# A change to a kernel

A Trainium2 kernel in raw Bass. Each change is traced through the code before it is run; then its result is given, and at the end why.

## The kernel

This version passes the check below. Parts that the changes do not touch are left out, as marked.

~~~python
from contextlib import ExitStack
import numpy as np
import concourse.bass as bass
from concourse import mybir
F32 = mybir.dt.float32
BF16 = mybir.dt.bfloat16
F32R = mybir.dt.float32r
I32 = mybir.dt.int32
ALU = mybir.AluOpType
ACT = mybir.ActivationFunctionType
AX = mybir.AxisListType
P = 128
CTX = 2048
KT_N = CTX // P
BANK = 512
NB = CTX // BANK
H = 16
E = 8
LEAVES = 256
# ... lines 20 to 34 stand in the diff
        ("l2f_gb", E), ("l3x_g", P), ("conf_b", E), ("wealth", E)]
W_A = [("l0x", 4 * P), ("l0a_q", P), ("l0a_k", P), ("l0a_v", P), ("l0a_o", P),
       ("l0f_q", 64), ("l0f_k", 64), ("l0f_v", 64), ("l0f_o", P), ("l0f_r", E),
# ... lines 38 to 44 stand in the diff
W_C = [("q", P), ("k", P), ("v", P), ("m1", 32), ("m2", H), ("p", P), ("fc", 4 * P), ("cp", 4 * P), ("conf", E)]
# ... lines 46 to 53 stand in the diff
    return sum(n for _, n in pack)
class Steps:
    def __init__(self, sem):
        self.sem, self.order, self.value, self.taken = sem, [], {}, 0
    def plan(self, *names):
        for n in names:
            assert n not in self.value, n
            self.order.append(n)
            self.value[n] = len(self.order)
    def at(self, name):
        return self.value[name]
    def now(self, name):
        assert self.order[self.taken] == name, (self.order[self.taken], name)
        self.taken += 1
        return 1
def build(nc, dram, out, scratch, dbg=None):
    ctx = ExitStack()
    with ctx:
        def sb(name, shape, dt=F32):
            return ctx.enter_context(nc.sbuf_tensor(name, shape, dt))
        def sem(name):
            return ctx.enter_context(nc.semaphore(name))
# ... lines 76 to 82 stand in the diff
        keysT = sb("keysT", [P, CTX])
        values_t = sb("values", [P, CTX + 32])
        probs = sb("probs", [P, 2, CTX])
        probsT = sb("probsT", [P, 4, BANK])
        xs = sb("xs", [P, 2, P])
        xb = sb("xb", [P, P])
        xn = sb("xn", [P, P])
        xnT = sb("xnT", [P, P])
        tA = sb("tA", [P, P])
        tB = sb("tB", [P, P])
# ... lines 93 to 96 left out
        tG = sb("tG", [P, P])
        st = sb("st", [P, 6])
        mv = sb("mv", [P, 4])
# ... lines 100 to 106 stand in the diff
        small3 = sb("small3", [P, 64])
        small4 = sb("small4", [P, 64])
        seen = sb("seen", [P, 4])
        nmax = sb("nmax", [P, H])
# ... lines 111 to 122 stand in the diff
            base = rows_t if n == "rows" else tiles[n]
            o = 0
            for name, w in pack:
                at[name if n != "w_a" else "w_" + name] = base[:, o:o + w]
                o += w
        def inside(base, pack):
            o = base
            for name, w in PACKS[pack]:
# ... lines 131 to 142 stand in the diff
        sbq = sb("sbq", [P, CTX])
        def over(name, shape, offset):
# ... lines 145 to 151 left out
        w_vo = region[:, 2 * REG + 3 * CTX:3 * REG]
        b2rows = sbq[:, 8 * P:]
        ident = at["ident"]
# ... lines 155 to 162 stand in the diff
        linked = {"v": 0, "a": 0, "g": 0}
        def vl(dve, ins):
            linked["v"] += 1
            ins.then_inc(v_link, 1)
            dve.wait_ge(v_link, linked["v"])
# ... lines 168 to 181 left out
        def mm(o, lhsT, rhs, start=True, stop=True):
            return nc.tensor.matmul(o, lhsT, rhs, start=start, stop=stop)
        def tr(o, i, n=P):
            return nc.tensor.transpose(o, i, ident[0:n, 0:n])
        def bc(ap, axis, shape):
            return ap.unsqueeze(axis).broadcast_to(shape)
        x_at = {n: i % 2 for i, n in enumerate(STAGES)}
        def stack_keys(sp, tag, high):
            sp.wait_ge(A.sem, A.at((tag, "k", 3)))
            sp.wait_ge(G.sem, G.at((tag, "low")))
# ... lines 192 to 199 left out
        def load(name, dst, src):
            load_n[name] = load_n.get(name, 0) + 16
            nc.sync.dma_start(dst, src).then_inc(loads[name], 16)
        def loaded(eng, name):
            eng.wait_ge(loads[name], {"node": 32, "keys_l1x": 19 * 16, "keys_l2x": 256}.get(name, 16))
        @on("sp")
        def _(sp):
            load("x", xs[:, 0, :], dram["x"])
            load("first", tiles["first"][:, :], dram["first"])
            load("mask", keysT[96:97, :].bitcast(I32), dram["mask"])
            load("cols", tiles["cols"][:, :], dram["cols"])
            load("ctxT", ctxT[:, :], dram["ctxT"])
            load("rows", rows_t[:, :], dram["rows"].partition_broadcast(P))
            load("ctx", values, dram["ctx"])
            load("w_a", tiles["w_a"][:, :], dram["w_a"])
# ... lines 215 to 240 stand in the diff
            hankel = bass.AP(scratch.tensor, 0, [[1, P], [255, H], [1, P]])
            load("bias", biases.rearrange("p (h t) -> p h t", h=H), hankel)
            sp.wait_ge(V.sem, V.at("l2x.o"))
            load("ctx2", values[:, :, 0:P], dram["ctx"])
            load("l2f_b2", b2rows, dram["l2f_b2"].partition_broadcast(P))
            sp.wait_ge(V.sem, V.at("l2f.x"))
            load("w_l3f", region[:, 0:REG], dram["w_l3f"])
            sp.wait_ge(T.sem, T.at(("l3x", "w", H - 1)))
# ... lines 249 to 252 left out
        def norm_vector(dve, tag, src, eps=EPS):
# ... lines 254 to 256 left out
            dve.wait_ge(G.sem, G.at(tag + ".rstd"))
            nc.vector.tensor_scalar(xn[:, :], src, mv[:, 0:1], mv[:, 3:4], ALU.subtract,
                                    ALU.mult).then_inc(V.sem, V.now(tag + ".xn"))
        def norm_gpsimd(pool, tag):
            pool.wait_ge(V.sem, V.at(tag + ".var"))
            nc.gpsimd.tensor_tensor(mv[:, 3:4], mv[:, 2:3], half[:, 0:1], ALU.pow).then_inc(G.sem, G.now(tag + ".rstd"))
# ... lines 263 to 265 left out
        def turn_tensor(pe, tag, src, ready, bank=7, n=P):
            pe.wait_ge(V.sem, V.at(ready))
            tr(ps[0:n, bank, 0:P], src, P).then_inc(T.sem, T.now(tag + ".turned"))
        def turn_vector(dve, tag, dst, bank=7, n=P):
            dve.wait_ge(T.sem, T.at(tag + ".turned"))
# ... lines 271 to 281 left out
        def end_vector(dve, tag, src, base, ready):
            dve.wait_ge(T.sem, T.at(ready))
            nc.vector.tensor_tensor(xs[:, 1 - x_at[tag], :], src, base, ALU.add).then_inc(V.sem, V.now(tag + ".x"))
# ... lines 285 to 364 left out
        def ctx_vector(dve, tag, nh, scale, after=None):
# ... lines 366 to 380 left out
        def ctx_scalar(act, tag, nh, scale):
            for g in range(nh):
# ... lines 383 to 385 left out
                for half in range(2):
                    o = half * 2 * BANK
                    nc.scalar.activation(probs[:, g % 2, o:o + 2 * BANK],
                                         ps[:, 2 * half:2 * half + 2, :].rearrange("p a b -> p (a b)"), ACT.Exp,
                                         bias=nmax[:, g:g + 1], scale=scale,
# ... lines 391 to 407 left out
        def self_tensor(pe, tag, n, hd, qT, kbd, first=None):
# ... lines 409 to 459 left out
            vl(dve, nc.vector.tensor_tensor(small2[:, :], small2[:, :], at["before"], ALU.mult))
# ... lines 461 to 473 left out
        def moe_tensor(pe, tag, w_in, w_gate, w_out, xT, per, midway=None):
            ng = tag_groups[tag]
            def made(g):
# ... lines 477 to 501 left out
        def moe_scalar(act, tag, func, bias):
            for g in range(tag_groups[tag]):
# ... lines 504 to 509 left out
                else:
                    if g >= 2:
                        act.wait_ge(T.sem, T.at((tag, "o", g - 2)))
                    for j in range(4):
                        m = nc.scalar.activation(probs[:, 1, o + j * P:o + (j + 1) * P], ps[:, g % 2, j * P:(j + 1) * P],
                                                 func, bias=bias[:, 4 * g + j:4 * g + j + 1])
# ... lines 516 to 531 left out
            nc.gpsimd.memset(vaug[:, 0:H * 9], 1.0).then_inc(G.sem, G.now("const"))
        def hidden_vector(dve):
# ... lines 534 to 540 left out
            nc.vector.tensor_scalar(keys_r["l1x"][96:97, 0, :], z, seen[96:97, 1:2], HIDDEN, ALU.mult,
                                    ALU.mult).then_inc(V.sem, V.now("mask.row"))
        ramped, steps = probs[0:4, 0, 0:64], probs[0:64, 0, 64:64 + H]
        def distance_tensor(pe, i):
            if i == 1:
                loaded(pe, "const")
                mm(ps[0:4, 5, 256:320], at["w_coeff"][0:64, :], at["ramp"][0:64, :]).then_inc(T.sem, T.now("d.1"))
# ... lines 548 to 551 left out
            else:
                mm(ps[0:H, 7, 128:128 + 255], steps, at["dist"][0:64, :]).then_inc(T.sem, T.now("d.3"))
# ... lines 554 to 558 left out
        def l0x():
# ... lines 560 to 580 left out
            def _(pe):
# ... lines 582 to 592 left out
                tr(ps[0:1, 7, 0:P], s[:, 2:3]).then_inc(T.sem, T.now("l0x.row"))
# ... lines 594 to 598 left out
                mm(ps[:, 5, 0:P], tB[:, :], ident).then_inc(T.sem, T.now("l0x.rd"))
# ... lines 600 to 606 left out
            def _(dve):
                loaded(dve, "x")
                dve.wait_ge(G.sem, G.at("const"))
# ... lines 610 to 617 left out
                nc.vector.tensor_tensor_reduce(tC[:, :], xn[:, :], at["w1"], 1.0, 0.0, ALU.mult, ALU.add, s[:, 0:1])
# ... lines 619 to 651 left out
            def _(pool):
                norm_gpsimd(pool, tag)
# ... lines 654 to 660 stand in the diff
            start_plan(tag)
            T.plan("d.2", "l0a.qkv", "mask.any", "d.3")
            V.plan("d.2", "l0a.v", "mask", "l0a.q", "l0a.k", "d.3")
# ... lines 664 to 671 left out
            def _(pe):
# ... lines 673 to 677 left out
                m.then_inc(T.sem, T.now("l0a.qkv"))
                mm(ps[:, 5, 300:301], one[96:97, :], seen[96:97, 1:2]).then_inc(T.sem, T.now("mask.any"))
# ... lines 680 to 682 left out
                mm(ps[:, 3, 0:P], tB[:, :], tC[:, :]).then_inc(T.sem, T.now("l0a.kv"))
# ... lines 684 to 698 left out
            def _(dve):
# ... lines 700 to 703 left out
                dve.wait_ge(T.sem, T.at("l0a.qkv"))
                nc.vector.tensor_tensor(tC[:, :], ps[:, 2, 0:P], at["l0a_bv"], ALU.add).then_inc(V.sem, V.now("l0a.v"))
                dve.wait_ge(T.sem, T.at("mask.any"))
                vl(dve, nc.vector.tensor_copy(seen[:, 2:3], ps[:, 5, 300:301]))
                nc.vector.tensor_scalar(seen[:, 0:1], seen[:, 2:3], float(1.0 / np.sqrt(P)), None, ALU.mult)
                nc.vector.tensor_scalar(seen[:, 3:4], seen[:, 2:3], float(-1.0 / np.sqrt(P)), None,
                                        ALU.mult).then_inc(V.sem, V.now("mask"))
# ... lines 711 to 723 left out
        def l0f():
# ... lines 725 to 743 left out
            def _(pe):
                keys_tensor(pe, "l1x", at["w_l1x_k"], (0, 1, 2, 3))
                start_tensor(pe, tag)
                pe.wait_ge(V.sem, V.at("l0f.xn.T"))
                mm(ps[0:64, 4, 0:P], at["w_l0f_q"], xnT[:, :])
                mm(ps[0:64, 5, 0:P], at["w_l0f_k"], xnT[:, :])
                mm(ps[:, 6, 0:64], xnT[:, :], at["w_l0f_v"]).then_inc(T.sem, T.now("l0f.qkv"))
                values_tensor(pe, "l1x", at["w_l1x_v"], (0, 1, 2, 3), tuple(("k", b) for b in range(4)))
                pe.wait_ge(V.sem, V.at("l0f.qkv"))
                pe.wait_ge(A.sem, A.at(("l1x", "v", 3)))
                self_tensor(pe, tag, 64, 4, tC, probs[:, 0, :])
                pe.wait_ge(V.sem, V.at("l0f.o.T"))
                mm(ps[:, 7, 0:P], tB[0:64, :], at["w_l0f_o"][0:64, :]).then_inc(T.sem, T.now("l0f.mla"))
                turn_tensor(pe, "l0f.mla", tC[:, :], "l0f.mla", 6)
                pe.wait_ge(V.sem, V.at("l0f.mla.T"))
                mm(ps[:, 7, 0:E], tD[:, :], at["w_l0f_r"]).then_inc(T.sem, T.now("l0f.route"))
# ... lines 760 to 762 left out
            def _(dve):
                dve.wait_ge(V.sem, V.at("l0a.x"))
                start_vector(dve, tag, None)
                dve.wait_ge(T.sem, T.at("l0f.qkv"))
# ... lines 767 to 829 left out
        def keys_plan(tag):
            T.plan(*((tag, "kp", b) for b in range(NB)))
            A.plan(*((tag, "k", b) for b in range(NB)))
        def keys_tensor(pe, tag, wk, banks):
            for b in range(NB):
                mm(ps[:, banks[b], :], wk, ctxT[:, b * BANK:(b + 1) * BANK]).then_inc(T.sem, T.now((tag, "kp", b)))
        def keys_scalar(act, tag, bias, banks, high):
            for b in range(NB):
                act.wait_ge(T.sem, T.at((tag, "kp", b)))
                for o in (keysT[:, b * BANK:(b + 1) * BANK], high[:, b * BANK:(b + 1) * BANK].bitcast(F32R)):
                    if bias is None:
                        m = nc.scalar.copy(o, ps[:, banks[b], :])
                    else:
                        m = nc.scalar.activation(o, ps[:, banks[b], :], ACT.Identity, bias=bias)
                m.then_inc(A.sem, A.now((tag, "k", b)))
        def keys_gpsimd(pool, tag, high):
            pool.wait_ge(A.sem, A.at((tag, "k", NB - 1)))
            nc.gpsimd.tensor_tensor(keysT[:, :], keysT[:, :], high[:, :], ALU.subtract).then_inc(G.sem, G.now((tag, "low")))
        def values_plan(tag):
            T.plan(*((tag, "vp", b) for b in range(4)))
            A.plan(*((tag, "v", b) for b in range(4)))
        def values_tensor(pe, tag, wv, banks, after):
            for b in range(4):
                if after[b] is not None:
                    pe.wait_ge(A.sem, A.at((tag,) + after[b]))
                for j in range(4):
                    t = 4 * b + j
                    m = mm(ps[:, banks[b], j * P:(j + 1) * P], ctxT[:, t * P:(t + 1) * P], wv)
                m.then_inc(T.sem, T.now((tag, "vp", b)))
        def values_scalar(act, tag, banks):
            for b in range(4):
                act.wait_ge(T.sem, T.at((tag, "vp", b)))
                nc.scalar.copy(values_t[:, b * BANK:(b + 1) * BANK], ps[:, banks[b], :]).then_inc(
                    A.sem, A.now((tag, "v", b)))
        def cross(tag, before, w, scale, masked, q_bias, v_bias, o_bias, pack):
# ... lines 865 to 884 left out
            def _(pe):
# ... lines 886 to 918 left out
                mm(ps[:, 4, 0:P], tB[:, :], w("o")).then_inc(T.sem, T.now(tag + ".y"))
            @on("dve")
            def _(dve):
# ... lines 922 to 927 left out
                low = hi[32:64, :]
# ... lines 929 to 942 left out
                def gather(dve, n):
                    dve.wait_ge(T.sem, T.at((tag, "pv", 4 * n + 3, 3)))
                    nc.vector.tensor_copy(keysT[:, n * BANK:(n + 1) * BANK], ps[:, 6 + n % 2, :]).then_inc(
# ... lines 946 to 948 left out
                nc.vector.tensor_copy(tA[:, :].rearrange("p (h w) -> p h w", h=H),
                                      bc(small[:, 16:32], 2, [P, H, 8])).then_inc(V.sem, V.now(tag + ".rd"))
# ... lines 951 to 962 left out
            def _(act):
                act.wait_ge(T.sem, T.at(tag + ".q"))
                loaded(act, "keys_" + tag)
                if masked:
                    for t in range(4):
                        c = slice(t * P, (t + 1) * P)
                        m = nc.scalar.activation(hi[0:96, c].bitcast(F32R), ps[0:96, 4, c], ACT.Identity,
                                                 bias=q_bias[0:96, t:t + 1])
# ... lines 971 to 975 left out
            def _(pool):
                norm_gpsimd(pool, tag)
                pool.wait_ge(V.sem, V.at(tag + ".qs"))
                for t in range(1, 4):
                    spread(nc.gpsimd, t).then_inc(G.sem, G.now((tag, "q", t)))
        def l1a():
# ... lines 982 to 993 left out
            def _(pe):
# ... lines 995 to 999 left out
                mm(ps[:, 2, 0:P], xnT[:, :], w[:, 2 * P:3 * P]).then_inc(T.sem, T.now("l1a.qkv"))
                pe.wait_ge(V.sem, V.at("l1a.qkv"))
                mm(ps[:, 3, 0:P], tB[:, :], tC[:, :])
                mm(ps[:, 4, 0:P], tB[:, :], one[:, :]).then_inc(T.sem, T.now("l1a.kv"))
                pe.wait_ge(V.sem, V.at("l1a.kv"))
                mm(ps[:, 5, 0:P], tA[:, :], tD[:, :])
                mm(ps[:, 6, 0:P], tA[:, :], tE[:, :]).then_inc(T.sem, T.now("l1a.num"))
                turn_tensor(pe, "l1a.o", tF[:, :], "l1a.o", 7)
                pe.wait_ge(V.sem, V.at("l1a.o.T"))
                mm(ps[:, 0, 0:P], tG[:, :], at["w_l1a_p"]).then_inc(T.sem, T.now("l1a.y"))
            @on("dve")
            def _(dve):
                dve.wait_ge(V.sem, V.at("l1x.x"))
                start_vector(dve, tag, at["l1a_b"])
                dve.wait_ge(T.sem, T.at("l1a.qkv"))
                nc.vector.tensor_scalar(tA[:, :], ps[:, 0, 0:P], 0.0, None, ALU.max)
                nc.vector.tensor_scalar(tB[:, :], ps[:, 1, 0:P], 0.0, None, ALU.max)
                nc.vector.tensor_scalar(tC[:, :], ps[:, 2, 0:P], 0.0, None, ALU.max).then_inc(V.sem, V.now("l1a.qkv"))
# ... lines 1018 to 1024 left out
                turn_vector(dve, "l1a.o", tG, 7)
                end_vector(dve, tag, ps[:, 0, 0:P], xb[:, :], "l1a.y")
            @on("pool")
# ... lines 1028 to 1106 stand in the diff
                i = first + j
                vl(dve, nc.vector.tensor_tensor(probs[:, 0, j * NODES:(j + 1) * NODES], logits(j),
# ... lines 1109 to 1113 left out
            for d in range(1, DEPTH):
                w = 2 ** d
                dst = paths[:, 0:count, :] if d == DEPTH - 1 else \
                    levels[:, d % 2, 0:count * 2 * w].rearrange("p (n k) -> p n k", n=count)
                for j in range(count):
                    m = nc.vector.tensor_tensor(dst[:, j].rearrange("p (k s) -> p k s", s=2),
# ... lines 1120 to 1130 stand in the diff
            tag = "l1f"
            norm_plan("l1f")
            V.plan("l1f.sd")
            G.plan("l1f.sd")
            V.plan("l1f.xx")
            G.plan("l1f.xx")
# ... lines 1137 to 1145 stand in the diff
            A.plan("l1f.p")
            V.plan("l1f.p")
            turn_plan("l1f.p")
            T.plan("l1f.av")
            V.plan("l1f.y")
# ... lines 1151 to 1175 stand in the diff
                pe.wait_ge(V.sem, V.at("l1f.p.T"))
                mm(ps[:, 1, 0:P], tG[:, :], tE[:, :]).then_inc(T.sem, T.now("l1f.av"))
# ... lines 1178 to 1188 stand in the diff
                norm_vector(dve, "l1f", xs[:, x_at[tag], :])
                dve.wait_ge(V.sem, V.at("l1f.xn"))
# ... lines 1191 to 1194 left out
                dve.wait_ge(G.sem, G.at("l1f.sd"))
                nc.vector.tensor_scalar(mv[:, 2:3], mv[:, 3:4], 1e-5, None, ALU.add).then_inc(V.sem, V.now("l1f.xx"))
                dve.wait_ge(G.sem, G.at("l1f.xx"))
                nc.vector.tensor_scalar(tA[:, :], xn[:, :], mv[:, 0:1], mv[:, 3:4], ALU.subtract,
                                        ALU.mult).then_inc(V.sem, V.now("l1f.xh"))
                turn_vector(dve, "l1f.xh", xnT)
# ... lines 1201 to 1209 stand in the diff
                dve.wait_ge(T.sem, T.at("l1f.s"))
                vl(dve, nc.vector.tensor_reduce(s[:, 0:1], ps[:, 0, 0:P], AX.X, ALU.max))
# ... lines 1212 to 1218 left out
                nc.vector.tensor_tensor(tB[:, :], ps[:, 1, 0:P], tA[:, :], ALU.add).then_inc(V.sem, V.now("l1f.y"))
                turn_vector(dve, "l1f.y", xnT, 7)
# ... lines 1221 to 1238 stand in the diff
                pool.wait_ge(V.sem, V.at("l1f.sd"))
# ... lines 1240 to 1246 stand in the diff
            T.plan("l2a.qkv")
            V.plan("l2a.qkv")
            G.plan("l3x.split")
# ... lines 1250 to 1253 left out
            def _(pe):
# ... lines 1255 to 1262 left out
                mm(ps[:, 6, 0:P], xnT[:, :], w[:, 2 * P:3 * P]).then_inc(T.sem, T.now("l2a.qkv"))
                pe.wait_ge(V.sem, V.at("l2a.qkv"))
                self_tensor(pe, tag, P, 8, tC, probs[:, 0, :], True)
                pe.wait_ge(V.sem, V.at("l2a.o.T"))
                mm(ps[:, 7, 0:P], tB[:, :], at["w_b.l2a_o"]).then_inc(T.sem, T.now("l2a.y"))
            @on("dve")
            def _(dve):
                dve.wait_ge(V.sem, V.at("l2x.x"))
                start_vector(dve, tag, None)
                dve.wait_ge(T.sem, T.at("l2a.qkv"))
# ... lines 1273 to 1277 left out
                spread_heads(probs[:, 0, :], tD, at["hm8"], P).then_inc(V.sem, V.now("l2a.qkv"))
# ... lines 1279 to 1284 left out
            def _(pool):
                norm_gpsimd(pool, tag)
                gl(pool, nc.gpsimd.tensor_copy(ctx_hi[:, :], ctxT[:, :]))
                nc.gpsimd.tensor_tensor(ctx_lo[:, :], ctxT[:, :], ctx_hi[:, :].bitcast(F32),
                                        ALU.subtract).then_inc(G.sem, G.now("l3x.split"))
        def l2f():
# ... lines 1291 to 1312 left out
            T.plan("l2f.y")
            V.plan("l2f.x")
# ... lines 1315 to 1320 stand in the diff
                    c = h // 2
                    m = mm(ps[:, 4 + 2 * (h % 2) + c // 4, (c % 4) * P:(c % 4 + 1) * P],
                           at["w_b.l3x_v"][r:r + 64, c * P:(c + 1) * P], at["w_b.l3x_o1"][r:r + 64, c * P:(c + 1) * P])
# ... lines 1324 to 1332 left out
                mm(ps[:, 6, 0:P], xnT[:, :], w[:, 2 * P:3 * P]).then_inc(T.sem, T.now("l2f.qkv"))
                pe.wait_ge(V.sem, V.at("l2f.qkv"))
                self_tensor(pe, tag, P, 8, tC, probs[:, 0, :], True)
                pe.wait_ge(V.sem, V.at("l2f.o.T"))
                mm(ps[:, 7, 0:P], tB[:, :], at["w_b.l2f_p"]).then_inc(T.sem, T.now("l2f.ap"))
                turn_tensor(pe, "l2f2.h", tB[:, :], "l2f2.h", 6)
                pe.wait_ge(V.sem, V.at("l2f2.h.T"))
                mm(ps[:, 7, 0:E], xnT[:, :], at["w_b.l2f_g"]).then_inc(T.sem, T.now("l2f.route"))
                loaded(pe, "w_l2f")
                def rank(pe):
                    pe.wait_ge(V.sem, V.at("l2f.mask"))
# ... lines 1344 to 1350 left out
            def affine(dve, ready, name, dst, scale, bias):
                dve.wait_ge(V.sem, V.at(ready))
                vl(dve, nc.vector.tensor_tensor(dst[:, :], xn[:, :], scale, ALU.mult))
                nc.vector.tensor_tensor(dst[:, :], dst[:, :], bias, ALU.add).then_inc(V.sem, V.now(name))
            @on("dve")
            def _(dve):
# ... lines 1357 to 1364 left out
                dve.wait_ge(T.sem, T.at("l2f.qkv"))
                nc.vector.tensor_scalar(tC[:, :], ps[:, 4, 0:P], at["l2f_bq"], float(8 ** -0.5), ALU.add, ALU.mult)
                vl(dve, nc.vector.tensor_scalar(tD[:, :], ps[:, 5, 0:P], at["l2f_bk"], None, ALU.add))
# ... lines 1368 to 1370 left out
                spread_heads(probs[:, 0, :], tD, at["hm8"], P).then_inc(V.sem, V.now("l2f.qkv"))
                self_vector(dve, tag, P, 8)
                dve.wait_ge(T.sem, T.at("l2f.ap"))
                nc.vector.tensor_tensor(tG[:, :], ps[:, 7, 0:P], xb[:, :], ALU.add).then_inc(V.sem, V.now("l2f.x1"))
# ... lines 1375 to 1381 left out
                nc.vector.tensor_tensor(s[:, 32:40], s[:, 16:24], s[:, 24:32], ALU.mult).then_inc(V.sem, V.now("l2f.mask"))
# ... lines 1383 to 1533 left out
        def l3a():
# ... lines 1535 to 1604 left out
                nc.vector.tensor_scalar(tA[0:32, :], ps[0:32, 6, 0:P], at["l3a_bm1"][0:32, :], 0.0, ALU.add,
                                        ALU.max).then_inc(V.sem, V.now("l3a.m1"))
                nc.vector.tensor_scalar(s[0:H, 0:1], at["l3a_bm2"][0:H, :], -1.0, None,
                                        ALU.mult).then_inc(V.sem, V.now("l3a.nb"))
# ... lines 1609 to 1640 left out
            def _(act):
# ... lines 1642 to 1646 left out
                nc.scalar.activation(tB[0:H, :], ps[0:H, 7, 0:P], ACT.Exp, bias=s[0:H, 0:1],
                                     scale=-1.0).then_inc(A.sem, A.now("l3a.z"))
# ... lines 1649 to 1655 left out
        def l3f():
# ... lines 1657 to 1700 left out
            def _(act):
                act.wait_ge(V.sem, V.at("l3f.conf"))
                nc.scalar.activation(s[:, 8:16], s[:, 0:8], ACT.Exp, scale=-1.0).then_inc(A.sem, A.now("l3f.conf"))
                act.wait_ge(V.sem, V.at("l3f.bm"))
                nc.scalar.activation(s[:, 0:8], s[:, 16:24], ACT.Exp, bias=s[:, 40:41]).then_inc(A.sem, A.now("l3f.w"))
# ... lines 1706 to 1709 left out
        paths = sbq[:, 0:3 * LEAVES].rearrange("p (n k) -> p n k", n=3)
# ... lines 1711 to 1730 left out
        def _(sp):
            sp.wait_ge(V.sem, V.at("l3f.x"))
            nc.sync.dma_start(out, xs[:, 1 - x_at["l3f"], :]).then_inc(stored, 16)
            if dbg is not None:
                sp.wait_ge(dbg_stored, 16 * len(STAGES))
            sp.wait_ge(stored, 16)
# ... lines 1737 to 1769 left out
def constants():
# ... lines 1771 to 1785 left out
    c["before"] = np.tile((e[None, :] < e[:, None]).reshape(1, E * E), (P, 1))
# ... lines 1787 to 1792 left out
    ramp = np.linspace(0.0, 1.0, 64).astype(f)
    lag = r[None, :] - r[:, None]
    c["ramp"] = np.concatenate([np.where(lag >= 0, ramp[np.clip(lag, 0, 63)], 0.0), np.zeros((64, 64))])
# ... lines 1796 to 1801 stand in the diff
    a = {k: np.asarray(v) for k, v in inputs.items()}
    def tall(m):
        n = m.shape[0] // P
        return m.reshape(n, P, -1).transpose(1, 0, 2).reshape(P, -1)
    def col(v, n=P):
        return np.concatenate([v.reshape(-1, 1), np.zeros((P - v.size, 1), v.dtype)]) if v.size < P else v.reshape(-1, P).T
    def pad(m):
        return np.concatenate([m, np.zeros((P - m.shape[0], m.shape[1]), m.dtype)])
    def side(parts, pack):
        got = [np.ascontiguousarray(p).reshape(P, -1) for p in parts]
        assert [g.shape[1] for g in got] == [w for _, w in pack], [(g.shape[1], n, w) for g, (n, w) in zip(got, pack)]
        return np.ascontiguousarray(np.concatenate(got, axis=1))
# ... lines 1814 to 1817 left out
    d["x"] = a["x"].reshape(P, P)
    ctx = a["ctx_1024"].reshape(CTX, P)
# ... lines 1820 to 1830 stand in the diff
            a["L1_attn_proj_bias"], a["L2_xattn_b_o"], a["L2_ffn_ln1_scale"], a["L2_ffn_ln1_bias"], bq[2 * P:],
            a["L2_ffn_b_attnproj"], a["L2_ffn_ln2_scale"], a["L2_ffn_ln2_bias"], a["L2_ffn_b_gate"],
            a["L3_xattn_gamma"], a["L3_ffn_conf_b"], a["L3_ffn_wealth"]]
    assert [r.size for r in rows] == [w for _, w in ROWS]
    d["rows"] = np.concatenate([r.reshape(-1) for r in rows])
    d["w_a"] = side([tall(a["L0_xattn_W_qv"]), a["L0_attn_Wq"], a["L0_attn_Wk"], a["L0_attn_Wv"], a["L0_attn_Wo"],
                     a["L0_ffn_q_w"].reshape(P, H, 8)[:, :, :4], a["L0_ffn_k_w"], a["L0_ffn_v_w"], a["L0_ffn_o_w"], a["L0_ffn_router_w"],
                     fourfold(a["L1_xattn_Wq"].T), a["L1_xattn_Wk"].T, a["L1_xattn_Wv"].T, a["L1_xattn_Wo"].T,
                     a["L1_attn_qkv_weight"].T, a["L1_attn_proj_weight"].T, pad(a["L2_attn_coeffs"][:, :64].T),
                     pad(a["L2_attn_Wpos"].T)], W_A)
# ... lines 1841 to 1851 stand in the diff
                     a["L3_xattn_w_q"], tall(np.ascontiguousarray(wkv[:, :8 * P].T)), tall(np.ascontiguousarray(wkv[:, 8 * P:].T)),
                     tall(a["L3_xattn_w_out1"]), a["L3_xattn_w_out2"]], W_B)
    d["w_c"] = side([a["L3_attn_Wq"].T, a["L3_attn_Wk"].T, a["L3_attn_Wv"].T, a["L3_attn_Wm1"].T,
# ... lines 1855 to 1863 left out
def kernel(**inputs):
# ... lines 1865 to 1868 left out
    dram = {}
    for n, v in arrays.items():
        dram[n] = nc.dram_tensor("in_" + n, v.shape, mybir.dt.from_np(v.dtype), kind="ExternalInput").ap()
# ... lines 1872 to 1877 left out
~~~

## The check

Each version is built for the chip and then run in the instruction-level simulator with its race detector on. The run must end, and the outputs must be finite and agree with the reference within bounds. A version can fail by a data race, a semaphore race, a deadlock, NaN or inf, wrong values, a read of memory that it has not written, or a refusal by the build. The simulator fills memory that was never written with NaN and refuses most reads of bytes that still belong to an earlier tile.

## Change 1, to the kernel above

~~~diff
--- before.py
+++ after.py
@@ -20,15 +20,15 @@
 NODES = LEAVES - 1
 DEPTH = 8
 LW = 16
-CH = LEAVES * LW // P
+LEAF = 2 * LW * P + LW + P
 EPS = 1e-5
 HIDDEN = -2.0 ** 99
 FIRST = [("ident", P)]
 CONST = [("causal", P), ("cos", P), ("sin", P), ("tri", P), ("iota1", P), ("hm8", H),
          ("hm4", H), ("bm8", P), ("bm4", P), ("before", E * E), ("gather", 16), ("flip", P), ("hm32", 4), ("hm32m", 4), ("strip", 2 * P - 8),
-         ("ramp", 64), ("dist", 255)]
+         ("ramp", 64), ("dist", 255), ("leaf", LEAVES)]
 COLS = [("w2", 1), ("w3", 1), ("l0f_qb", 1), ("l0f_kb", 1), ("l0f_b1", 16), ("l1x_bq", 4), ("l1x_bk", 1), ("l1x_bv", 1),
-        ("fff_b1", 4 * CH), ("l2f_bq", 1), ("l2f_bk", 1), ("l2f_bfc", 32), ("l3a_bm1", 1), ("l3a_bm2", 1)]
+        ("l2f_bq", 1), ("l2f_bk", 1), ("l2f_bfc", 32), ("l3a_bm1", 1), ("l3a_bm2", 1)]
 ROWS = [("b_sim", 1), ("w1", P), ("l0x_b", P), ("l0a_bq", P), ("l0a_bk", P), ("l0a_bv", P), ("l0a_bo", P),
         ("l0f_vb", 64), ("l0f_ob", P), ("l0f_rb", E), ("l1x_bo", P), ("l1a_b", P),
         ("l2x_b", P), ("ln1_s", P), ("ln1_b", P), ("l2f_bv", P), ("l2f_ap", P), ("ln2_s", P), ("ln2_b", P),
@@ -38,7 +38,6 @@
        ("l1x_q", 4 * P), ("l1x_k", P), ("l1x_v", P), ("l1x_o", P),
        ("l1a_qkv", 3 * P), ("l1a_p", P), ("coeff", 4), ("wpos", H)]
 W_L0F = [("w1", E * 2 * P), ("w2", E * 2 * P)]
-W_FFF = [("w1", LEAVES * LW), ("w2", LEAVES * LW)]
 W_B = [("l2x_q", 4 * P), ("l2x_k", P), ("l2x_v", P), ("l2x_o", P), ("l2a_qkv", 3 * P), ("l2a_o", P),
        ("l2f_qkv", 3 * P), ("l2f_p", P), ("l2f_g", E), ("l3x_q", 8 * P), ("l3x_k", 8 * P), ("l3x_v", 8 * P),
        ("l3x_o1", 8 * P), ("l3x_o2", P)]
@@ -46,8 +45,7 @@
 W_L2F = [("w1", E * 4 * P), ("w2", E * 4 * P)]
 W_L3F = [("gate", E * 4 * P), ("up", E * 4 * P)]
 W_L3D = [("down", E * 4 * P)]
-PACKS = {"first": FIRST, "const": CONST, "cols": COLS, "w_a": W_A, "w_l0f": W_L0F, "w_q": W_FFF, "w_k": W_FFF, "w_v": W_FFF,
-         "w_f": W_FFF, "w_b": W_B, "w_c": W_C, "w_l2f": W_L2F, "w_l3f": W_L3F, "w_l3d": W_L3D}
+PACKS = {"first": FIRST, "const": CONST, "cols": COLS, "w_a": W_A, "w_l0f": W_L0F, "w_b": W_B, "w_c": W_C, "w_l2f": W_L2F, "w_l3f": W_L3F, "w_l3d": W_L3D}
 STAGES = ("l0x", "l0a", "l0f", "l1x", "l1a", "l1f", "l2x", "l2a", "l2f", "l3x", "l3a", "l3f")
 DEBUG = False
 def width(pack):
@@ -76,7 +74,7 @@
         ps = ctx.enter_context(nc.psum_tensor("banks", [P, 8, BANK], F32))
         tiles = {n: sb("p_" + n, [P, width(PACKS[n])]) for n in ("first", "const", "cols", "w_a")}
         rows_t = sb("p_rows", [P, width(ROWS)])
-        REG = 2 * LEAVES * LW
+        REG = 8192
         region_at = -(-nc.sbuf_base // 32) * 32
         region = sb("region", [P, 3 * REG])
         ctxT = sb("ctxT", [P, CTX])
@@ -100,7 +98,8 @@
         half = sb("half", [P, 2])
         one = sb("one", [P, P])
         identb = sb("identb", [P, P], BF16)
-        picks = sb("picks", [P, 16 * P], BF16)
+        leaf_at = sb("leaf_at", [P, 4])
+        leaf_no = sb("leaf_no", [P, 4], mybir.dt.uint32)
         causalb = sb("causalb", [P, P], BF16)
         small = sb("small", [P, 64])
         small2 = sb("small2", [P, 64])
@@ -111,12 +110,9 @@
         wsum = sb("wsum", [P, 2, H])
         vaug = sb("vaug", [P, H * 9 + 32])
         values = values_t[:, 0:CTX].rearrange("p (t n) -> p t n", n=P)
-        ffb2 = sb("ffb2", [P, 8 * P])
         shared = sb("shared", [P, 16 * P])
         nodew = shared[:, 0:4 * NODES]
         nbias = shared[:, 8 * P:8 * P + 4 * NODES]
-        maskTb = sb("maskTb", [P, 2, P], BF16)
-        maskT = sb("maskT", [P, 2, P])
         U = ps[:, 6, :]
         at = {}
         for n, pack in (*((n, PACKS[n]) for n in tiles), ("rows", ROWS)):
@@ -131,12 +127,12 @@
                 at[pack + "." + name] = region[:, o:o + w]
                 o += w
             return o
-        for i, t in enumerate(("w_q", "w_k", "w_v")):
-            inside(i * REG, t)
-        inside(0, "w_f")
+        leaves = {n: region[:, o:o + LEAF] for n, o in (("q", 0), ("v", LEAF), ("k", 2 * REG), ("f", 0))}
+        w_b_at = 2 * REG - width(W_B) - width(W_C)
+        assert w_b_at >= max(2 * LEAF, REG)
         inside(2 * REG, "w_l0f")
         inside(0, "w_l2f")
-        assert inside(inside(REG, "w_b"), "w_c") <= 2 * REG
+        inside(inside(w_b_at, "w_b"), "w_c")
         inside(0, "w_l3f")
         inside(2 * REG, "w_l3d")
         sbq_at = -(-nc.sbuf_base // 32) * 32
@@ -155,8 +151,8 @@
         T, V, A, G = (Steps(sem(n)) for n in ("tensor_steps", "vector_steps", "scalar_steps", "gpsimd_steps"))
         v_link, a_link, g_link = sem("vector_link"), sem("scalar_link"), sem("gpsimd_link")
         loads = {n: sem("loaded_" + n) for n in
-                 ("x", "first", "const", "cols", "rows", "w_a", "ctxT", "ctx", "mask", "w_l0f", "l0f_b2", "node", "ffb2", "w_q",
-                  "w_k", "w_v", "w_f", "w_b", "w_c", "w_l2f", "l2f_b2", "w_l3f", "w_l3d", "ctx2", "bias", "keys_l1x", "keys_l2x")}
+                 ("x", "first", "const", "cols", "rows", "w_a", "ctxT", "ctx", "mask", "w_l0f", "l0f_b2", "node",
+                  "leaf_q", "leaf_k", "leaf_v", "leaf_f", "w_b", "w_c", "w_l2f", "l2f_b2", "w_l3f", "w_l3d", "ctx2", "bias", "keys_l1x", "keys_l2x")}
         load_n = {}
         stored = sem("stored")
         bias_out = sem("bias_stored")
@@ -215,26 +211,18 @@
             load("const", tiles["const"][:, :], dram["const"])
             load("w_l0f", region[:, 2 * REG:2 * REG + width(W_L0F)], dram["w_l0f"])
             load("l0f_b2", b2rows, dram["l0f_b2"].partition_broadcast(P))
-            load("w_q", region[:, 0:REG], dram["w_q"])
-            load("ffb2", ffb2[:, :], dram["ffb2"])
             sp.wait_ge(V.sem, V.at("d.3"))
             nc.sync.dma_start(scratch, dists[:, :]).then_inc(bias_out, 16)
             stack_keys(sp, "l1x", shared[:, :])
-            sp.wait_ge(V.sem, V.at("l0f.x"))
-            load("w_v", region[:, 2 * REG:3 * REG], dram["w_v"])
             loaded(sp, "keys_l1x")
             load("node", nodew, dram["node"])
             load("node", nbias, dram["nbias"].partition_broadcast(P))
             sp.wait_ge(V.sem, V.at("l1x.o"))
-            load("w_k", region[:, REG:2 * REG], dram["w_k"])
-            sp.wait_ge(T.sem, T.at(("fo", "q", 7)))
-            load("w_f", region[:, 0:REG], dram["w_f"])
-            sp.wait_ge(T.sem, T.at(("fo", "k", 7)))
-            load("w_b", region[:, REG:REG + width(W_B)], dram["w_b"])
-            load("w_c", region[:, REG + width(W_B):REG + width(W_B) + width(W_C)], dram["w_c"])
-            sp.wait_ge(T.sem, T.at(("fo", "v", 7)))
+            load("w_b", region[:, w_b_at:w_b_at + width(W_B)], dram["w_b"])
+            load("w_c", region[:, w_b_at + width(W_B):2 * REG], dram["w_c"])
+            sp.wait_ge(T.sem, T.at(("o", "k")))
             stack_keys(sp, "l2x", probsT[:, :, :].rearrange("p a b -> p (a b)"))
-            sp.wait_ge(T.sem, T.at(("fo", "f", 7)))
+            sp.wait_ge(T.sem, T.at(("o", "f")))
             load("w_l2f", region[:, 0:REG], dram["w_l2f"])
             sp.wait_ge(bias_out, 16)
             sp.wait_ge(V.sem, V.at("l1f.x"))
@@ -654,7 +642,6 @@
                 loaded(pool, "first")
                 loaded(pool, "const")
                 nc.gpsimd.tensor_copy(identb[:, :], ident)
-                nc.gpsimd.tensor_copy(picks[:, :].rearrange("p (k w) -> p k w", w=LW), bc(ident, 2, [P, P, LW]))
                 nc.gpsimd.tensor_copy(causalb[:, :], at["causal"]).then_inc(G.sem, G.now("prelude"))
         def l0a():
             tag = "l0a"
@@ -1028,79 +1015,70 @@
             def _(pool):
                 norm_gpsimd(pool, tag)
         TREES = ("q", "k", "v", "f")
-        def tree_plan(i):
-            n = TREES[i]
-            T.plan(("fm", n))
-            V.plan(("fm", n))
-            for g in range(9):
-                if g < 8:
-                    T.plan(("fa", n, g))
-                    A.plan(("fr", n, g))
-                    V.plan(("fh", n, g))
-                if g:
-                    T.plan(("fo", n, g - 1))
-        def tree_tensor(pe, i, xT, turned):
-            n = TREES[i]
-            loaded(pe, "w_" + n)
-            o = ps[:, 4 + i % 4, 0:P]
-            w1, w2 = at[f"w_{n}.w1"], at[f"w_{n}.w2"]
-            mask = paths[:, i % 3, :]
-            tr(ps[:, 0, 0:P], mask[:, 0:P])
-            tr(ps[:, 0, P:2 * P], mask[:, P:2 * P]).then_inc(T.sem, T.now(("fm", n)))
-            pe.wait_ge(V.sem, V.at(("fm", n)))
-            loaded(pe, "ffb2")
+        def tree_plan(n, func=False):
+            if func:
+                V.plan(("hb", n))
+                A.plan(("hf", n))
+            else:
+                V.plan(("h", n))
+            V.plan(("p", n, 0), ("p", n, 1))
+            A.plan(("p", n, 2), ("p", n, 3))
+            T.plan(("o", n))
+        def tree_gather(pool, n):
+            i = TREES.index(n)
+            load_n["leaf_" + n] = 16
+            nc.gpsimd.indirect_dma_start(leaves[n], None, dram["tree_" + n],
+                                         bass.IndirectOffsetOnAxis(leaf_no[:, i:i + 1], 0)).then_inc(loads["leaf_" + n], 16)
+        def units(n):
+            i = TREES.index(n)
+            return small3[:, LW * i:LW * (i + 1)]
+        def second(n, c):
+            return leaves[n][:, LW * P + 4 * c * P:LW * P + 4 * (c + 1) * P]
+        def tree_tensor(pe, n, turned):
+            o = ps[:, 4 + TREES.index(n), 0:P]
+            for c in range(4):
+                made = A if c >= 2 else V
+                pe.wait_ge(made.sem, made.at(("p", n, c)))
+                for j in range(5 if c == 3 else 4):
+                    w = second(n, c)[:, j * P:(j + 1) * P] if j < 4 else leaves[n][:, LEAF - P:LEAF]
+                    if turned:
+                        m = mm(o, w, ident, c == j == 0, j == 4)
+                    else:
+                        m = mm(o, ident, w, c == j == 0, j == 4)
+            m.then_inc(T.sem, T.now(("o", n)))
+        def tree_vector(dve, n, x, func=False):
+            loaded(dve, "leaf_" + n)
+            h = units(n)
+            w1 = leaves[n]
+            for j in range(LW):
+                w = w1[:, j * P:(j + 1) * P]
+                m = nc.vector.tensor_tensor_reduce(w, x, w, 1.0, 0.0, ALU.mult, ALU.add, h[:, j:j + 1])
+            vl(dve, m)
+            m = nc.vector.tensor_tensor(h, h, w1[:, 2 * LW * P:2 * LW * P + LW], ALU.add)
+            if func:
+                m.then_inc(V.sem, V.now(("hb", n)))
+                dve.wait_ge(A.sem, A.at(("hf", n)))
+            else:
+                vl(dve, m)
+                nc.vector.tensor_scalar(h, h, 0.0, None, ALU.max).then_inc(V.sem, V.now(("h", n)))
+                dve.wait_ge(V.sem, V.at(("h", n)))
             for c in range(2):
-                b2 = ffb2[:, (2 * i + c) * P:(2 * i + c + 1) * P]
-                if turned:
-                    mm(o, b2, maskT[:, c, :], c == 0, False)
-                else:
-                    mm(o, maskT[:, c, :], b2, c == 0, False)
-            for g in range(9):
-                if g < 8:
-                    if g >= 2:
-                        pe.wait_ge(A.sem, A.at(("fr", n, g - 2)))
-                        pe.wait_ge(V.sem, V.at(("fh", n, g - 2)))
-                    for j in range(4):
-                        c = 4 * g + j
-                        mm(ps[:, g % 2, j * P:(j + 1) * P], w1[:, c * P:(c + 1) * P], xT)
-                    for j in range(4):
-                        c = 4 * g + j
-                        pick = picks[:, (c % 16) * P:(c % 16 + 1) * P]
-                        m = mm(ps[:, 2 + g % 2, j * P:(j + 1) * P], pick, maskTb[:, c // 16, :])
-                    m.then_inc(T.sem, T.now(("fa", n, g)))
-                if g:
-                    pe.wait_ge(V.sem, V.at(("fh", n, g - 1)))
-                    for j in range(4):
-                        c = 4 * (g - 1) + j
-                        h = probs[:, 1, (g - 1) % 2 * BANK + j * P:(g - 1) % 2 * BANK + (j + 1) * P]
-                        w = w2[:, c * P:(c + 1) * P]
-                        m = mm(o, w, h, False, c == CH - 1) if turned else mm(o, h, w, False, c == CH - 1)
-                    m.then_inc(T.sem, T.now(("fo", n, g - 1)))
-        def tree_scalar(act, i, func):
-            n = TREES[i]
-            for g in range(8):
-                act.wait_ge(T.sem, T.at(("fa", n, g)))
-                if g >= 2:
-                    act.wait_ge(V.sem, V.at(("fh", n, g - 2)))
-                o = g % 2 * BANK
+                w = second(n, c).rearrange("p (j n) -> p j n", n=P)
+                nc.vector.tensor_tensor(w, w, bc(h[:, 4 * c:4 * c + 4], 2, [P, 4, P]), ALU.mult).then_inc(
+                    V.sem, V.now(("p", n, c)))
+        def tree_scalar(act, n, func=None):
+            h = units(n)
+            if func is None:
+                act.wait_ge(V.sem, V.at(("h", n)))
+            else:
+                act.wait_ge(V.sem, V.at(("hb", n)))
+                nc.scalar.activation(h, h, func).then_inc(A.sem, A.now(("hf", n)))
+                act.wait_ge(A.sem, A.at(("hf", n)))
+            for c in range(2, 4):
                 for j in range(4):
-                    c = 4 * g + j
-                    m = nc.scalar.activation(probs[:, 0, o + j * P:o + (j + 1) * P], ps[:, g % 2, j * P:(j + 1) * P],
-                                             func, bias=at["fff_b1"][:, i * CH + c:i * CH + c + 1])
-                m.then_inc(A.sem, A.now(("fr", n, g)))
-        def tree_vector(dve, i):
-            n = TREES[i]
-            dve.wait_ge(T.sem, T.at(("fm", n)))
-            nc.vector.tensor_copy(maskT[:, :, :].rearrange("p a b -> p (a b)"), ps[:, 0, 0:2 * P])
-            nc.vector.tensor_copy(maskTb[:, :, :].rearrange("p a b -> p (a b)"),
-                                  ps[:, 0, 0:2 * P]).then_inc(V.sem, V.now(("fm", n)))
-            for g in range(8):
-                dve.wait_ge(A.sem, A.at(("fr", n, g)))
-                if g >= 2:
-                    dve.wait_ge(T.sem, T.at(("fo", n, g - 2)))
-                o = g % 2 * BANK
-                nc.vector.tensor_tensor(probs[:, 1, o:o + BANK], probs[:, 0, o:o + BANK], ps[:, 2 + g % 2, :],
-                                        ALU.mult).then_inc(V.sem, V.now(("fh", n, g)))
+                    w = second(n, c)[:, j * P:(j + 1) * P]
+                    m = nc.scalar.activation(w, w, ACT.Copy, scale=h[:, 4 * c + j:4 * c + j + 1])
+                m.then_inc(A.sem, A.now(("p", n, c)))
         def walk_vector(dve, first, count, name):
             ways = probs[:, 1, 0:count * 2 * LEAVES].rearrange("p (n k s) -> p n k s", n=count, s=2)
             for j in range(count):
@@ -1120,11 +1098,14 @@
                                                 bc(cur[:, j], 2, [P, w, 2]), ways[:, j, w - 1:2 * w - 1, :], ALU.mult)
                     if j < count - 1:
                         continue
-                    if d == DEPTH - 1:
-                        m.then_inc(V.sem, V.now(name))
-                    else:
-                        vl(dve, m)
+                    vl(dve, m)
                 cur = dst
+            for j in range(count):
+                m = nc.vector.tensor_tensor_reduce(paths[:, j, :], paths[:, j, :], at["leaf"], 1.0, 0.0, ALU.mult,
+                                                   ALU.add, leaf_at[:, first + j:first + j + 1])
+            vl(dve, m)
+            nc.vector.tensor_copy(leaf_no[:, first:first + count], leaf_at[:, first:first + count]).then_inc(
+                V.sem, V.now(name))
         def logits(j):
             return ps[:, 1 + j // 2, (j % 2) * 256:(j % 2) * 256 + NODES]
         def l1f():
@@ -1137,9 +1118,12 @@
             V.plan("l1f.xh")
             turn_plan("l1f.xh")
             T.plan("l1f.nodes")
+            keys_plan("l2x")
+            values_plan("l2x")
             V.plan("l1f.paths")
-            for i in range(3):
-                tree_plan(i)
+            G.plan(("l2x", "low"))
+            for n in "qkv":
+                tree_plan(n)
             V.plan("l1f.qkv")
             T.plan("l1f.s")
             V.plan("l1f.m")
@@ -1151,25 +1135,24 @@
             turn_plan("l1f.y")
             T.plan("l1f.nodef")
             V.plan("l1f.pathf")
-            keys_plan("l2x")
-            G.plan(("l2x", "low"))
-            values_plan("l2x")
-            tree_plan(3)
+            tree_plan("f", True)
             V.plan("l1f.x")
             s = small4
             @on("pe")
             def _(pe):
-                pe.wait_ge(G.sem, G.at("prelude"))
                 turn_tensor(pe, "l1f.xh", tA[:, :], "l1f.xh")
                 pe.wait_ge(V.sem, V.at("l1f.xh.T"))
                 loaded(pe, "node")
                 for j in range(3):
                     m = mm(logits(j), xnT[:, :], nodew[:, j * NODES:(j + 1) * NODES])
                 m.then_inc(T.sem, T.now("l1f.nodes"))
-                pe.wait_ge(V.sem, V.at("l1f.paths"))
-                tree_tensor(pe, 0, xnT[:, :], True)
-                tree_tensor(pe, 1, xnT[:, :], True)
-                tree_tensor(pe, 2, xnT[:, :], False)
+                loaded(pe, "w_b")
+                keys_tensor(pe, "l2x", at["w_b.l2x_k"], (3, 4, 5, 6))
+                values_tensor(pe, "l2x", at["w_b.l2x_v"], (7, 3, 4, 5), (None, ("k", 0), ("k", 1), ("k", 2)))
+                pe.wait_ge(A.sem, A.at(("l2x", "v", 3)))
+                tree_tensor(pe, "q", True)
+                tree_tensor(pe, "k", True)
+                tree_tensor(pe, "v", False)
                 pe.wait_ge(V.sem, V.at("l1f.qkv"))
                 mm(ps[:, 0, 0:P], tC[:, :], tD[:, :]).then_inc(T.sem, T.now("l1f.s"))
                 turn_tensor(pe, "l1f.p", tF[:, :], "l1f.p", 7)
@@ -1178,11 +1161,7 @@
                 turn_tensor(pe, "l1f.y", tB[:, :], "l1f.y", 7)
                 pe.wait_ge(V.sem, V.at("l1f.y.T"))
                 mm(logits(0), xnT[:, :], nodew[:, 3 * NODES:4 * NODES]).then_inc(T.sem, T.now("l1f.nodef"))
-                loaded(pe, "w_b")
-                keys_tensor(pe, "l2x", at["w_b.l2x_k"], (2, 3, 4, 5))
-                values_tensor(pe, "l2x", at["w_b.l2x_v"], (6, 4, 5, 6), (None, ("k", 2), ("k", 3), ("v", 0)))
-                pe.wait_ge(V.sem, V.at("l1f.pathf"))
-                tree_tensor(pe, 3, xnT[:, :], False)
+                tree_tensor(pe, "f", False)
             @on("dve")
             def _(dve):
                 dve.wait_ge(V.sem, V.at("l1a.x"))
@@ -1201,9 +1180,9 @@
                 loaded(dve, "node")
                 dve.wait_ge(T.sem, T.at("l1f.nodes"))
                 walk_vector(dve, 0, 3, "l1f.paths")
-                for i in range(3):
-                    tree_vector(dve, i)
-                dve.wait_ge(T.sem, T.at(("fo", "v", 7)))
+                for n in "qkv":
+                    tree_vector(dve, n, tA[:, :])
+                dve.wait_ge(T.sem, T.at(("o", "v")))
                 nc.vector.tensor_copy(tC[:, :], ps[:, 4, 0:P])
                 nc.vector.tensor_copy(tD[:, :], ps[:, 5, 0:P])
                 nc.vector.tensor_copy(tE[:, :], ps[:, 6, 0:P]).then_inc(V.sem, V.now("l1f.qkv"))
@@ -1221,18 +1200,18 @@
                 vl(dve, nc.vector.tensor_tensor(xb[:, :], xs[:, x_at[tag], :], tB[:, :], ALU.add))
                 dve.wait_ge(T.sem, T.at("l1f.nodef"))
                 walk_vector(dve, 3, 1, "l1f.pathf")
-                tree_vector(dve, 3)
-                end_vector(dve, tag, ps[:, 7, 0:P], xb[:, :], ("fo", "f", 7))
+                tree_vector(dve, "f", tB[:, :], True)
+                end_vector(dve, tag, ps[:, 7, 0:P], xb[:, :], ("o", "f"))
             @on("act")
             def _(act):
-                for i in range(3):
-                    tree_scalar(act, i, ACT.Relu)
+                keys_scalar(act, "l2x", None, (3, 4, 5, 6), probsT[:, :, :].rearrange("p a b -> p (a b)"))
+                values_scalar(act, "l2x", (7, 3, 4, 5))
+                for n in "qkv":
+                    tree_scalar(act, n)
                 act.wait_ge(V.sem, V.at("l1f.m"))
                 nc.scalar.activation(tF[:, :], ps[:, 0, 0:P], ACT.Exp, bias=s[:, 1:2], scale=float(1.0 / np.sqrt(P)),
                                      accum_out=s[:, 2:3]).then_inc(A.sem, A.now("l1f.p"))
-                keys_scalar(act, "l2x", None, (2, 3, 4, 5), probsT[:, :, :].rearrange("p a b -> p (a b)"))
-                values_scalar(act, "l2x", (6, 4, 5, 6))
-                tree_scalar(act, 3, ACT.Gelu)
+                tree_scalar(act, "f", ACT.Gelu)
             @on("pool")
             def _(pool):
                 norm_gpsimd(pool, "l1f")
@@ -1240,7 +1219,13 @@
                 nc.gpsimd.tensor_tensor(mv[:, 3:4], mv[:, 2:3], half[:, 1:2], ALU.pow).then_inc(G.sem, G.now("l1f.sd"))
                 pool.wait_ge(V.sem, V.at("l1f.xx"))
                 nc.gpsimd.tensor_tensor(mv[:, 3:4], mv[:, 2:3], half[:, 0:1], ALU.pow).then_inc(G.sem, G.now("l1f.xx"))
+                pool.wait_ge(V.sem, V.at("l1f.paths"))
+                for n in "qkv":
+                    tree_gather(pool, n)
                 keys_gpsimd(pool, "l2x", probsT[:, :, :].rearrange("p a b -> p (a b)"))
+                pool.wait_ge(V.sem, V.at("l1f.pathf"))
+                pool.wait_ge(T.sem, T.at(("o", "q")))
+                tree_gather(pool, "f")
         def l2a():
             tag = "l2a"
             start_plan(tag)
@@ -1315,6 +1300,7 @@
             s = small4
             @on("pe")
             def _(pe):
+                pe.wait_ge(G.sem, G.at("prelude"))
                 pe.wait_ge(V.sem, V.at("l2a.x"))
                 for h in range(H):
                     r = 64 * (h % 2)
@@ -1796,6 +1782,7 @@
     far = (np.abs(np.arange(255) - 127).astype(f) / f(P - 1)).astype(f)
     step = np.clip(np.round(far * f(63)), 0, 63)
     c["dist"] = (i[:, None] == step[None, :])
+    c["leaf"] = np.tile(np.arange(LEAVES)[None, :], (P, 1))
     return {name: np.concatenate([c[n].astype(f).reshape(P, w) for n, w in pack], axis=1)
             for name, pack in (("first", FIRST), ("const", CONST))}
 def packed(inputs):
@@ -1820,11 +1807,10 @@
     d["ctxT"] = np.ascontiguousarray(ctx.T)
     d["ctx"] = np.ascontiguousarray(ctx.reshape(KT_N, P, P).transpose(1, 0, 2))
     d["mask"] = a["mask_Bx1x1xS2_if1"].reshape(1, CTX)
-    b1 = [a[f"L1_ffn_{t}_b1"].reshape(CH, P).T for t in "qkvf"]
     bq = a["L2_ffn_b_qkv"]
     d["cols"] = side([col(ws[P:2 * P]), col(ws[2 * P:]), col(a["L0_ffn_q_b"].reshape(H, 8)[:, :4].reshape(-1)),
                       col(a["L0_ffn_k_b"]), a["L0_ffn_b1"].reshape(16, P).T, fourfold(a["L1_xattn_bq"].reshape(1, P)).reshape(4, P).T, col(a["L1_xattn_bk"]), col(a["L1_xattn_bv"]),
-                      np.concatenate(b1, axis=1), col(bq[0:P]), col(bq[P:2 * P]), a["L2_ffn_b_fc"].reshape(32, P).T,
+                      col(bq[0:P]), col(bq[P:2 * P]), a["L2_ffn_b_fc"].reshape(32, P).T,
                       col(a["L3_attn_bm1"]), col(a["L3_attn_bm2"])], COLS)
     rows = [a["L0_xattn_b_sim"], ws[0:P], a["L0_xattn_b_qv"], a["L0_attn_bq"], a["L0_attn_bk"], a["L0_attn_bv"],
             a["L0_attn_bo"], a["L0_ffn_v_b"], a["L0_ffn_o_b"], a["L0_ffn_router_b"], a["L1_xattn_bo"],
@@ -1841,11 +1827,11 @@
     d["w_l0f"] = side([a["L0_ffn_w1"].transpose(1, 0, 2).reshape(P, -1), tall(a["L0_ffn_w2"].reshape(-1, P))], W_L0F)
     d["l0f_b2"] = a["L0_ffn_b2"].reshape(-1)
     for t in "qkvf":
-        d["w_" + t] = side([a[f"L1_ffn_{t}_w1"].transpose(1, 0, 2).reshape(P, -1),
-                            tall(a[f"L1_ffn_{t}_w2"].reshape(-1, P))], W_FFF)
+        d["tree_" + t] = np.concatenate([a[f"L1_ffn_{t}_w1"].transpose(0, 2, 1).reshape(LEAVES, -1),
+                                         a[f"L1_ffn_{t}_w2"].reshape(LEAVES, -1), a[f"L1_ffn_{t}_b1"],
+                                         a[f"L1_ffn_{t}_b2"]], axis=1)
     d["node"] = np.concatenate([a[f"L1_ffn_{t}_nw"].T for t in "qkvf"], axis=1)
     d["nbias"] = np.concatenate([a[f"L1_ffn_{t}_nb"] for t in "qkvf"])
-    d["ffb2"] = np.concatenate([tall(a[f"L1_ffn_{t}_b2"]) for t in "qkvf"], axis=1)
     wkv = a["L3_xattn_w_kv"]
     d["w_b"] = side([fourfold(a["L2_xattn_W_q"]), a["L2_xattn_W_k"], a["L2_xattn_W_v"], a["L2_xattn_W_o"], a["L2_attn_Wqkv"].T,
                      a["L2_attn_Wout"].T, a["L2_ffn_w_qkv"], a["L2_ffn_w_attnproj"], a["L2_ffn_w_gate"],
~~~

### Trace

**Step 1: the hunks in order.**
- Constants: `LEAF = 2*LW*P + LW + P`, and a const column block `leaf` of 256. `fff_b1`, `W_FFF` and the packs `w_q/k/v/f` go.
- Tiles: `REG = 8192`. `picks`, `ffb2`, `maskT` and `maskTb` go; `leaf_at` and `leaf_no` (uint32) come.
- Region map: leaf blocks q, v, k, f; `w_b_at` moves.
- Semaphores: `leaf_q..leaf_f` replace `w_q..w_f` and `ffb2`.
- SP queue: `w_b`/`w_c` load after `l1x.o`, `stack_keys` after `("o","k")`, `w_l2f` after `("o","f")`.
- Prelude: the `picks` copy goes, and the PE wait on `prelude` moves to l2f.
- Trees: indirect gather, DVE dot products, DVE/ACT scaling, PE summing into banks 4 to 7.
- Walk: adds a leaf index. The l1f plans and queues move l2x keys/values ahead of the trees, with new banks.
- Host: `leaf`, `tree_*` arrays; `cols` shortened.

**Step 2: region arithmetic.** LEAF = 4096+16+128 = 4240. q is 0..4240, v 4240..8480, k 16384..20624, f 0..4240. width(W_B) = 512+384+384+128+384+128+8+4096+128 = 6152. width(W_C) = 384+32+16+128+512+512+8 = 1592. The sum is 7744, so `w_b_at` = 8640, at least 8480, and the assert holds. W_B ends at 14792, W_C at 16384 exactly, matching the load slice `w_b_at + width(W_B):2 * REG`. The old value of REG was 2*256*16 = 8192, so `w_vo` does not move.

**Step 3: does an earlier owner still hold these bytes?** w_b now lands at 8640..16384 after `V.at("l1x.o")`. The removed `w_k` load filled 8192..16384 after that same wait, so this range is no wider and no earlier. The q and v leaves sit where `w_q` was loaded early; the gathers wait `l1f.paths`, later than that. The k leaf overlaps w_l0f (16384..20480), whose readers end before `l0f.x`, far ahead of `l1f.paths`. What the left-out `over` lines place in the region is not printed.

**Step 4: reuse of leaf blocks.** Gather f overwrites q. Pool waits `("o","q")`; PE reached it only after V `("p","q",0/1)` and A `("p","q",2/3)`, so DVE and ACT are finished with q as well. `w_l2f` (0..8192) waits `("o","f")`, after o.q and o.v on the in-order PE. The l2x stack, which used to wait for w_v (16384..24576) to be free, now waits `("o","k")`, the only leaf there.

**Step 5: plan order against issue order.** T: nodes, kp 0..3, vp 0..3, o.q, o.k, o.v, s, p.turned, av, y.turned, nodef, o.f; PE issues the same list. A: k 0..3, v 0..3, p.q.2, p.q.3, then k and v trees, l1f.p, hf.f, p.f.2, p.f.3; ACT does keys, values, qkv, p, f. V: paths, then (h, p0, p1) three times, qkv, m, p, p.T, y, y.T, pathf, hb, p.f.0, p.f.1, x; this matches the emissions. G: rstd, sd, xx, low. Every `now` assertion is met.

**Step 6: can the queues lock?** SP issues w_b before it waits `("o","k")`, so PE's `loaded(pe, "w_b")` is satisfied. Pool issues three gathers, then waits A `("l2x","k",3)`, which needs only PE kp. DVE tree q needs leaf_q; PE o.q needs A v.3, which needs vp. Pool waits `pathf` for f while DVE waits `leaf_f` only after issuing pathf. DVE waits `("hf","f")`, and ACT gets there after l1f.p, whose `l1f.m` precedes it. No cycle appears.

**Step 7: PSUM banks.** Logits 0, 1, 2 use banks 1, 1, 2, read by the DVE walk while PE and ACT work on 3 to 7. Bank 7 held the xh transpose; PE waited `l1f.xh.T` before nodes, so vp 0 may write it. vp 1, 2, 3 reuse 3, 4, 5 after A k 0, 1, 2. Outputs in 4, 5, 6 start after A `("l2x","v",3)`, and A counts in order, so kp 3 in bank 6 is drained. For f, bank 7 last held the y transpose, read before `l1f.y.T`. Each engine pair on a bank is ordered.

**Step 8: keysT, probsT and values_t are written earlier now.** Could l1x or the walk still read them? ACT writes after T kp/vp, which follow the l1x matmuls on PE. The walk uses `probs`, `sbq` and `levels`; the definition of `levels` is left out, but formerly the f walk ran unordered beside the same ACT writes to keysT and probsT, which a race detector would have flagged had they overlapped.

**Step 9: the index.** For first=0, count=3, the last level is now followed by `vl`, then each `paths[:, j, :]` is reduced with `at["leaf"]` into leaf_at 0, 1, 2; another `vl`; a copy to leaf_no 0:3 carrying `paths`. For first=3, paths[:,0] feeds column 3. If the path is one-hot the sum is an exact integer 0..255, in bounds for 256 rows. The compare lines in the walk are not printed; the old code used these rows as selection masks, copied to bf16. Leaf order agrees: the removed `tall(b2)` paired leaf 128c+p with mask column 128c+p.

**Step 10: tree arithmetic.** Row layout: w1 transposed to [16,128] at 0, w2 at 2048, b1 at 4096, b2 at 4112. `w1[:, j*P:(j+1)*P]` for j=0, 7, 15 lies in 0..2048. `second(n,3)` is 3584..4096, b1 slice 4096..4112, b2 `LEAF - P:LEAF` = 4112..4240. x is token-major: tA is xh for qkv, and tB is y for f, the source of the transposed xnT used before. `c == j == 0` starts only at the first matmul, and j==4 exists only for c=3, giving 17 matmuls in one group. `mm(o, w, ident)` gives w transposed for q, k; `mm(o, ident, w)` gives w for v, f. Both agree with the old orientations.

**Step 11: same-engine hazards.** Are h[:, 0..14] covered when `vl` is on the last reduce only? VectorE's queue is strict FIFO and the increment rides on the last, so the earlier ones have finished. The bias add is followed by `vl` or the A.hf round trip, and the max by its own wait. ACT waits on its own `hf` before using h as scale. Tree columns in small3 are 0..15, 16..31, 32..47 and 48..63, disjoint. The in-place products read and write identical addresses. The 2x_2P overlap hazard in the Trainium skill's VectorE page concerns partially overlapping operands, so it does not bite.

**Step 12: legality.** The Trainium skill's DMA page puts indirect DMA on GpSimd, which is where it is issued; each leaf semaphore serves one DMA and waits for 16. Offsets are uint32 [128,1]. Its ScalarE page allows a [128,1] pointer scale; Copy with that scale has special operand handling that the skill does not detail. That leaves a modest doubt at build.

**Step 13: the moved prelude wait.** identb and causalb remain. The prelude is Pool's early step, and later G increments are waited on through every norm, so a reader in l2x or l2a would still follow it. The const column grows by 1 KiB while picks and ffb2 free 4 KiB each.

**Step 14: weighing.** No fault has followed from the printed lines. The riskiest access is gather f over q's block while q's products might be in use; `pool.wait_ge(T.sem, T.at(("o", "q")))` closes it. Remaining doubt lies in hidden overlays and the builder's view of the gather and Copy scale. The forecast is a pass.

Verdict before the run: it passes the check (chance of passing: 83 in 100).

### Result

The version passed the check.

## Why change 1 passed

A near version failed with a data race:

~~~text
RaceCondition: Single-core race (core 0)
WRITE(probs) without proper synchronization with prior op WRITE(probs) which is DVE instruction #268, but this WRITE is only synchronized with DVE instructions through #267.
Prior Instruction I-4085 : DVE TENSOR_TENSOR_REDUCE wait:S[vector_link]>=86 out=[dt.float32@probs_set:[[4096, 128], [1, 256]], dt.float32@leaf_at_set:[[4, 128], [1, 1]]] in=[dt.float32@sbq_set:[[2048, 128], [1, 256]], dt.float32@p_const_set+1711:[[1967, 128], [1, 256]], 0, 1] isa_opcode=174 verify=True op_name=TENSOR_TENSOR_REDUCE rd1_en=True subdim=0 shape=CustomDveShape.TTSS imm2=0.0 row=1 perf_max=0 stateful=False 
[cut]
~~~

From that version to this one:

~~~diff
--- before.py
+++ after.py
@@ -1052,6 +1052,6 @@
             w1 = leaves[n]
             for j in range(LW):
-                m = nc.vector.tensor_tensor_reduce(tG[:, :], x, w1[:, j * P:(j + 1) * P], 1.0, 0.0, ALU.mult, ALU.add,
-                                                   h[:, j:j + 1])
+                w = w1[:, j * P:(j + 1) * P]
+                m = nc.vector.tensor_tensor_reduce(w, x, w, 1.0, 0.0, ALU.mult, ALU.add, h[:, j:j + 1])
             vl(dve, m)
             m = nc.vector.tensor_tensor(h, h, w1[:, 2 * LW * P:2 * LW * P + LW], ALU.add)
@@ -1102,5 +1102,5 @@
                 cur = dst
             for j in range(count):
-                m = nc.vector.tensor_tensor_reduce(probs[:, 0, 0:LEAVES], paths[:, j, :], at["leaf"], 1.0, 0.0, ALU.mult,
+                m = nc.vector.tensor_tensor_reduce(paths[:, j, :], paths[:, j, :], at["leaf"], 1.0, 0.0, ALU.mult,
                                                    ALU.add, leaf_at[:, first + j:first + j + 1])
             vl(dve, m)
~~~

The easiest place to break was not the gather but the output that nobody reads. Each `tensor_tensor_reduce` also writes its elementwise product, and `vl` follows only the last reduce of each loop. Here the products go in place to separate bytes: `paths[:, j, :]` in `walk_vector`, and `w = w1[:, j * P:(j + 1) * P]` in `tree_vector`. The accumulators are separate columns too, so no two unwaited reduces write the same bytes.

The near version sent every walk product to `probs[:, 0, 0:LEAVES]`. Its message names I-4085, which reads the start of `sbq` and writes `leaf_at` at offset 0: the j = 0 reduce. A later write of `probs` was synchronized only through DVE #267, not #268. The later instruction is not named; it is likely the j = 1 reduce.

The deciding rule comes from the message: a write over bytes written by an earlier DVE instruction needs a wait that covers that instruction, same queue or not, or, on the same queue, an explicit drain between them. The VectorE page warns only of a same-engine read after write.

The near `tree_vector` had the same shape on `tG[:, :]`, 16 times in a row. That race is likely, but the run stopped earlier, so it is not run. The in-place form costs the leaf weights and paths, which nothing reads afterwards: the next walk rewrites the one row of `paths` that it reads, and w2, b1 and b2 lie beyond the 2048 overwritten columns.

The trace in hindsight. The forecast was right, but the deciding risk was only half closed. Step 11 checked the accumulator columns `h` and the in-place overlap; it never asked whether consecutive reduces share their product output. Steps 9 and 10 give the separate slices without using them for that.

Step 3 is false in "the q and v leaves sit where `w_q` was loaded early": v is 4240..8480 and `w_q` filled 0..8192, so 288 columns lie in the old `w_k` range. The gather's wait on `l1f.paths` still covers them.

Step 8 leaned on the old f walk, count 1, to clear a walk of count 3, with `levels` unprinted. Steps 12 and 13 rested on guesses about the builder and unseen readers. The pass settles these for the check, not for the chip.

To carry over. When unwaited reduces run in a loop, check the elementwise output as well as the accumulator: a discard buffer shared by two of them is a write after write that this checker reports, even on one engine.
